# Re-split of picked and gathered tables, a new cross-engine step order, and spread-out weight loads

A Trainium2 kernel in raw Bass, reviewed for correctness before it was run.

## The reference

~~~python
import numpy as np
import jax
import jax.numpy as jnp
def _softmax(x, axis=-1):
    return jax.nn.softmax(x, axis=axis)
def _gelu(x):
    return jax.nn.gelu(x, approximate=True)
def _silu(x):
    return jax.nn.silu(x)
def _sigmoid(x):
    return jax.nn.sigmoid(x)
def _layernorm(x, axis=-1, eps=1e-05):
    m = jnp.mean(x, axis=axis, keepdims=True)
    v = jnp.var(x, axis=axis, keepdims=True)
    return (x - m) / jnp.sqrt(v + eps)
def _scatter_add(tgt, idx, src, axis=0):
    return tgt.at[idx].add(src)
def _segment_sum(src, seg, n):
    return jax.ops.segment_sum(src, seg, n)
kernel_name = 'mk_dlrm_tower_d1_rec_r8_1448eb'
def setup_inputs(seed: int=0):
    np.random.seed(seed)
    _w = jnp.asarray
    def _rec_inputs():
        import jax
        import jax.numpy as jnp
        _tk = jax.random.key(seed)
        ids = jnp.stack([jax.random.randint(jax.random.fold_in(_tk, 200 + f), (512,), 0, v, jnp.int32) for f, v in enumerate([12500, 125000, 12500, 12500, 12500, 1250, 1000, 12500, 1250, 12500, 1000, 1000, 1000, 12500, 1250, 12500, 1250, 12500, 1000, 1000, 1000, 1000, 1000, 1000, 1000, 1000])], axis=1)
        tbl_0 = 0.05 * jax.random.normal(jax.random.fold_in(_tk, 500 + 0), (12500, 128), jnp.float32)
        tbl_1 = 0.05 * jax.random.normal(jax.random.fold_in(_tk, 500 + 1), (125000, 128), jnp.float32)
        tbl_2 = 0.05 * jax.random.normal(jax.random.fold_in(_tk, 500 + 2), (12500, 128), jnp.float32)
        tbl_3 = 0.05 * jax.random.normal(jax.random.fold_in(_tk, 500 + 3), (12500, 128), jnp.float32)
        tbl_4 = 0.05 * jax.random.normal(jax.random.fold_in(_tk, 500 + 4), (12500, 128), jnp.float32)
        tbl_5 = 0.05 * jax.random.normal(jax.random.fold_in(_tk, 500 + 5), (1250, 128), jnp.float32)
        tbl_6 = 0.05 * jax.random.normal(jax.random.fold_in(_tk, 500 + 6), (1000, 128), jnp.float32)
        tbl_7 = 0.05 * jax.random.normal(jax.random.fold_in(_tk, 500 + 7), (12500, 128), jnp.float32)
        tbl_8 = 0.05 * jax.random.normal(jax.random.fold_in(_tk, 500 + 8), (1250, 128), jnp.float32)
        tbl_9 = 0.05 * jax.random.normal(jax.random.fold_in(_tk, 500 + 9), (12500, 128), jnp.float32)
        tbl_10 = 0.05 * jax.random.normal(jax.random.fold_in(_tk, 500 + 10), (1000, 128), jnp.float32)
        tbl_11 = 0.05 * jax.random.normal(jax.random.fold_in(_tk, 500 + 11), (1000, 128), jnp.float32)
        tbl_12 = 0.05 * jax.random.normal(jax.random.fold_in(_tk, 500 + 12), (1000, 128), jnp.float32)
        tbl_13 = 0.05 * jax.random.normal(jax.random.fold_in(_tk, 500 + 13), (12500, 128), jnp.float32)
        tbl_14 = 0.05 * jax.random.normal(jax.random.fold_in(_tk, 500 + 14), (1250, 128), jnp.float32)
        tbl_15 = 0.05 * jax.random.normal(jax.random.fold_in(_tk, 500 + 15), (12500, 128), jnp.float32)
        tbl_16 = 0.05 * jax.random.normal(jax.random.fold_in(_tk, 500 + 16), (1250, 128), jnp.float32)
        tbl_17 = 0.05 * jax.random.normal(jax.random.fold_in(_tk, 500 + 17), (12500, 128), jnp.float32)
        tbl_18 = 0.05 * jax.random.normal(jax.random.fold_in(_tk, 500 + 18), (1000, 128), jnp.float32)
        tbl_19 = 0.05 * jax.random.normal(jax.random.fold_in(_tk, 500 + 19), (1000, 128), jnp.float32)
        tbl_20 = 0.05 * jax.random.normal(jax.random.fold_in(_tk, 500 + 20), (1000, 128), jnp.float32)
        tbl_21 = 0.05 * jax.random.normal(jax.random.fold_in(_tk, 500 + 21), (1000, 128), jnp.float32)
        tbl_22 = 0.05 * jax.random.normal(jax.random.fold_in(_tk, 500 + 22), (1000, 128), jnp.float32)
        tbl_23 = 0.05 * jax.random.normal(jax.random.fold_in(_tk, 500 + 23), (1000, 128), jnp.float32)
        tbl_24 = 0.05 * jax.random.normal(jax.random.fold_in(_tk, 500 + 24), (1000, 128), jnp.float32)
        tbl_25 = 0.05 * jax.random.normal(jax.random.fold_in(_tk, 500 + 25), (1000, 128), jnp.float32)
        _rk = jax.random.fold_in(_tk, 7)
        r_dense_features = -0.000520686 + 1.00062 * jax.random.normal(jax.random.fold_in(_rk, 101), (512, 128), jnp.float32)
        W_top1 = 0.0405887 * jax.random.normal(jax.random.fold_in(_tk, 801), (607, 512), jnp.float32)
        W_top2 = 0.0441942 * jax.random.normal(jax.random.fold_in(_tk, 802), (512, 256), jnp.float32)
        W_top3 = 0.0625 * jax.random.normal(jax.random.fold_in(_tk, 803), (256, 1), jnp.float32)
        b_top1 = jnp.zeros((512,), jnp.float32)
        b_top2 = jnp.zeros((256,), jnp.float32)
        return (r_dense_features, ids, tbl_0, tbl_1, tbl_2, tbl_3, tbl_4, tbl_5, tbl_6, tbl_7, tbl_8, tbl_9, tbl_10, tbl_11, tbl_12, tbl_13, tbl_14, tbl_15, tbl_16, tbl_17, tbl_18, tbl_19, tbl_20, tbl_21, tbl_22, tbl_23, tbl_24, tbl_25, W_top1, b_top1, W_top2, b_top2, W_top3)
    r_dense_features, ids, tbl_0, tbl_1, tbl_2, tbl_3, tbl_4, tbl_5, tbl_6, tbl_7, tbl_8, tbl_9, tbl_10, tbl_11, tbl_12, tbl_13, tbl_14, tbl_15, tbl_16, tbl_17, tbl_18, tbl_19, tbl_20, tbl_21, tbl_22, tbl_23, tbl_24, tbl_25, W_top1, b_top1, W_top2, b_top2, W_top3 = _rec_inputs()
    def _L0_rec_setup():
        import jax, jax.numpy as jnp
        import numpy as np
        NUM_SPARSE = 26
        EMBED_DIM = 128
        BATCH = 2048
        key = jax.random.key(seed)
        k1, k2 = jax.random.split(key)
        dense_features = jax.random.normal(k1, (BATCH, EMBED_DIM), dtype=jnp.float32)
        sparse_features = jax.random.normal(k2, (BATCH, NUM_SPARSE, EMBED_DIM), dtype=jnp.float32)
        return {'dense_features': dense_features, 'sparse_features': sparse_features}
    _L0_rec_all = _L0_rec_setup()
    _L0_rec_in = {k: v for k, v in _L0_rec_all.items() if k in ()}
    del _L0_rec_all
    return {'r_dense_features': r_dense_features, 'ids': ids, 'tbl_0': tbl_0, 'tbl_1': tbl_1, 'tbl_2': tbl_2, 'tbl_3': tbl_3, 'tbl_4': tbl_4, 'tbl_5': tbl_5, 'tbl_6': tbl_6, 'tbl_7': tbl_7, 'tbl_8': tbl_8, 'tbl_9': tbl_9, 'tbl_10': tbl_10, 'tbl_11': tbl_11, 'tbl_12': tbl_12, 'tbl_13': tbl_13, 'tbl_14': tbl_14, 'tbl_15': tbl_15, 'tbl_16': tbl_16, 'tbl_17': tbl_17, 'tbl_18': tbl_18, 'tbl_19': tbl_19, 'tbl_20': tbl_20, 'tbl_21': tbl_21, 'tbl_22': tbl_22, 'tbl_23': tbl_23, 'tbl_24': tbl_24, 'tbl_25': tbl_25, 'W_top1': W_top1, 'b_top1': b_top1, 'W_top2': W_top2, 'b_top2': b_top2, 'W_top3': W_top3}
def reference(r_dense_features, ids, tbl_0, tbl_1, tbl_2, tbl_3, tbl_4, tbl_5, tbl_6, tbl_7, tbl_8, tbl_9, tbl_10, tbl_11, tbl_12, tbl_13, tbl_14, tbl_15, tbl_16, tbl_17, tbl_18, tbl_19, tbl_20, tbl_21, tbl_22, tbl_23, tbl_24, tbl_25, W_top1, b_top1, W_top2, b_top2, W_top3):
    import jax
    import jax.numpy as jnp
    def _L0_rec_ref(dense_features, sparse_features):
        import jax, jax.numpy as jnp
        import numpy as np
        NUM_SPARSE = 26
        EMBED_DIM = 128
        BATCH = 2048
        F = NUM_SPARSE + 1
        combined = jnp.concatenate([dense_features[:, None, :], sparse_features], axis=1)
        interactions = jnp.einsum('bfd,bgd->bfg', combined, combined)
        iu, ju = jnp.triu_indices(F, k=1)
        interactions_flat = interactions[:, iu, ju]
        return jnp.concatenate([dense_features, interactions_flat], axis=1)
    e = jnp.stack([tbl_0[ids[:, 0]], tbl_1[ids[:, 1]], tbl_2[ids[:, 2]], tbl_3[ids[:, 3]], tbl_4[ids[:, 4]], tbl_5[ids[:, 5]], tbl_6[ids[:, 6]], tbl_7[ids[:, 7]], tbl_8[ids[:, 8]], tbl_9[ids[:, 9]], tbl_10[ids[:, 10]], tbl_11[ids[:, 11]], tbl_12[ids[:, 12]], tbl_13[ids[:, 13]], tbl_14[ids[:, 14]], tbl_15[ids[:, 15]], tbl_16[ids[:, 16]], tbl_17[ids[:, 17]], tbl_18[ids[:, 18]], tbl_19[ids[:, 19]], tbl_20[ids[:, 20]], tbl_21[ids[:, 21]], tbl_22[ids[:, 22]], tbl_23[ids[:, 23]], tbl_24[ids[:, 24]], tbl_25[ids[:, 25]]], axis=1)
    z = _L0_rec_ref(r_dense_features, e)
    z = z.reshape(z.shape[0], -1)
    h = jnp.concatenate([z, r_dense_features], axis=1)
    h = jnp.maximum(h @ W_top1 + b_top1, 0.0)
    h = jnp.maximum(h @ W_top2 + b_top2, 0.0)
    y = h @ W_top3
    return y
_drawn_inputs = setup_inputs
def setup_inputs(seed=0):
    import zlib
    import numpy as np
    out = dict(_drawn_inputs(seed))
    spreads = {'b_top1': (0.0, 0.1), 'b_top2': (0.0, 0.1)}
    factors = {}
    for name, (base, spread) in spreads.items():
        noise = np.random.default_rng([zlib.crc32(name.encode()), seed]).standard_normal(out[name].shape)
        drawn = base * np.exp(spread * noise) if base else spread * noise
        out[name] = jnp.asarray(drawn.astype(out[name].dtype))
    for name, factor in factors.items():
        out[name] = (out[name] * factor).astype(out[name].dtype)
    return out
~~~

## The kernel before

This version passed the check below.

~~~python
from contextlib import ExitStack
import concourse.bass as bass
from concourse import mybir
F32 = mybir.dt.float32
F32R = mybir.dt.float32r
BF16 = mybir.dt.bfloat16
I32 = mybir.dt.int32
I16 = mybir.dt.int16
ALU = mybir.AluOpType
ACT = mybir.ActivationFunctionType
P = 128
BATCH = 512
EMB = 128
TABLES = 26
FEATS = TABLES + 1
SLOTS = 32
TILES = BATCH // P
QUADS = P // SLOTS
GROUPS = P // QUADS
PICKED_ALL = [19, 20, 21, 22, 23, 24, 25]
PICKED_LATE = [10, 11, 12]
LATE_TILE = 2
PICK_ROWS = 1000
EMB_TILES = 2
COL_RING = 2
RING = 2
CHUNKS = 8
SMALL_HOT = 4
PR = PICK_ROWS // CHUNKS
PR16 = PR // 16 * 16
TURN = 4
def feature_groups(tile):
    picked = {table + 1 for table in PICKED_ALL + (PICKED_LATE if tile >= LATE_TILE else [])}
    groups = []
    for f in range(1, FEATS):
        if f in picked:
            continue
        if groups and groups[-1][1] == f and f - groups[-1][0] < TURN:
            groups[-1] = (groups[-1][0], f + 1)
        else:
            groups.append((f, f + 1))
    return groups
TURNS = [(t, f0, f1) for t in range(TILES) for f0, f1 in feature_groups(t)]
TURNED_BY = [sum(t <= tile for t, _, _ in TURNS) for tile in range(TILES)]
EMB_ROWS = max(f1 for _, _, f1 in TURNS) - 1
PICK_TABLE = PICKED_ALL + PICKED_LATE
PICK_FROM = [0] * len(PICKED_ALL) + [LATE_TILE * P] * len(PICKED_LATE)
PICKED = len(PICK_TABLE)
PAIR_AT = [i * (FEATS - 1) - i * (i - 1) // 2 for i in range(FEATS)]
PAIRS = FEATS * (FEATS - 1) // 2
KC = -(-PAIRS // P)
KLAST = PAIRS - (KC - 1) * P
WEIGHT_LOADS = 6
H1 = 512
H2 = 256
N1 = H1 // P
N2 = H2 // P
GRAM_HALF = GROUPS // 2
DOT_ROWS = P // GROUPS
BANK_ROWS = DOT_ROWS * QUADS
FILLS = -(-FEATS // BANK_ROWS)
ORDER = [
    ("hot", 0), ("dense", 0), ("hot", 1), ("pick", 0), ("hot", 2), ("turn", 1), ("pick", 1), ("hot", 3),
    ("turn", 2), ("pick", 2), ("hot", 4), ("turn", 3), ("pick", 3), ("hot", 5), ("turn", 4), ("pick", 4),
    ("hot", 6), ("turn", 5), ("pick", 5), ("hot", 7), ("turn", 7), ("pick", 6), ("hot", 8), ("gram", 1),
    ("turn", 8), ("gram", 2), ("pick", 7), ("turn", 9), ("weights", 0), ("gram", 4), ("turn", 10),
    ("pick", 8), ("rows", 0), ("gram", 5), ("cols", 0), ("gram", 6), ("hot", 9), ("layer1", 1), ("gram", 7),
    ("layer1", 2), ("turn", 11), ("gram", 8), ("layer1", 4), ("rows", 1), ("turn", 12), ("layer2", 2),
    ("cols", 1), ("layer3", 0), ("pick", 9), ("turn", 13), ("layer1", 6), ("turn", 15), ("gram", 9),
    ("layer1", 7), ("gram", 10), ("layer1", 8), ("gram", 11), ("turn", 16), ("gram", 12), ("rows", 2),
    ("layer2", 4), ("cols", 2), ("layer3", 1), ("turn", 17), ("layer1", 10), ("turn", 18), ("layer1", 11),
    ("turn", 19), ("turn", 20), ("layer1", 12), ("gram", 16), ("layer2", 5), ("rows", 3), ("layer2", 6),
    ("cols", 3), ("layer3", 2), ("layer1", 16), ("layer2", 8), ("layer3", 3),
]
def dlrm_program(nc, dense, ids_rows, ids_cols, tables, w1, w2, small, out):
    with ExitStack() as ctx:
        def sb(name, shape, dt):
            return ctx.enter_context(nc.sbuf_tensor(name, shape, dt))
        def bank(name):
            return ctx.enter_context(nc.psum_tensor(name, [P, 512], F32))
        def sem(name):
            return ctx.enter_context(nc.semaphore(name))
        row_ids = sb("row_ids", [P, TILES, TABLES], I32)
        col_ids = sb("col_ids", [P, COL_RING, BATCH], I32)
        col_ids16 = sb("col_ids16", [P, COL_RING, BATCH], I16)
        chunk_row = sb("chunk_row", [P, CHUNKS], I32)
        chunk_rows = sb("chunk_rows", [P, CHUNKS, BATCH], I16)
        dense_sb = sb("dense_sb", [P, TILES, EMB], F32)
        emb = sb("emb", [P, EMB_TILES, EMB_ROWS, EMB], F32)
        embT = sb("embT", [P, BATCH, SLOTS], F32)
        denseT = sb("denseT", [P, BATCH], F32)
        ident = sb("ident", [P, P], F32)
        ones = sb("ones", [P, P], F32)
        table = sb("table", [P, RING, CHUNKS, EMB], F32)
        table_hi = sb("table_hi", [P, 2, CHUNKS, EMB], F32R)
        table_lo = sb("table_lo", [P, 2, CHUNKS, EMB], F32R)
        small_hot = sb("small_hot", [P, SMALL_HOT, BATCH], BF16)
        one_hot = sb("one_hot", [P, 2, CHUNKS, BATCH], F32R)
        dots_buf = [sb("dots_even", [P, FEATS, GROUPS], F32), sb("dots_odd", [P, FEATS, GROUPS], F32)]
        pairs = sb("pairs", [GROUPS, QUADS, PAIRS], F32)
        pairsT = sb("pairsT", [P, KC, P], F32)
        w1_sb = sb("w1_sb", [P, KC + 2, H1], F32)
        w1_dense = sb("w1_dense", [P, H1], F32)
        w2_sb = sb("w2_sb", [P, N1, H2], F32)
        small_sb = sb("small_sb", [P, N1 + N2 + N2], F32)
        h1 = sb("h1", [P, N1, P], F32)
        h2 = sb("h2", [P, N2, P], F32)
        y_sb = sb("y_sb", [P, TILES], F32)
        b1 = small_sb[:, 0:N1]
        b2 = small_sb[:, N1:N1 + N2]
        w3 = small_sb[:, N1 + N2:N1 + 2 * N2]
        turn_ps = [bank("turn_ps0"), bank("turn_ps1")]
        pick_ps = [bank("pick_ps0"), bank("pick_ps1")]
        gram_ps = [bank("gram_ps0"), bank("gram_ps1")]
        row_ps = [bank("row_ps0"), bank("row_ps1")]
        layer1_ps = pick_ps
        layer2_ps = pick_ps
        y_ps = pick_ps[0]
        row_ids_in = sem("row_ids_in")
        col_ids_in = [sem(f"col_ids_in{j}") for j in range(PICKED)]
        dense_in = sem("dense_in")
        weights_in = sem("weights_in")
        table_in = [sem(f"table_in{j}") for j in range(PICKED)]
        rows_in = [sem(f"rows_in{x}") for x in range(len(TURNS))]
        out_stored = sem("out_stored")
        ones_set = sem("ones_set")
        ident_set = sem("ident_set")
        chunk_row_set = sem("chunk_row_set")
        chunk_rows_set = [sem("chunk_rows_set_act"), sem("chunk_rows_set_dve")]
        ids16_set = sem("ids16_set")
        pads_set = [sem("pads_set_dve"), sem("pads_set_pool")]
        w1_dense_set = sem("w1_dense_set")
        hi_set = sem("hi_set")
        lo_set = sem("lo_set")
        hot_set = sem("hot_set")
        small_hot_set = sem("small_hot_set")
        hot_widened = sem("hot_widened")
        picked = sem("picked")
        picked_out = sem("picked_out")
        dense_turned = sem("dense_turned")
        dense_out = sem("dense_out")
        turned = sem("turned")
        turned_out = sem("turned_out")
        gram_done = sem("gram_done")
        gram_out = sem("gram_out")
        rows_done = sem("rows_done")
        rows_out = [sem("rows_out_dve"), sem("rows_out_act")]
        cols_done = sem("cols_done")
        cols_out = [sem("cols_out_dve"), sem("cols_out_act")]
        layer1_done = sem("layer1_done")
        layer1_out = [sem("layer1_out_act"), sem("layer1_out_dve")]
        layer2_done = sem("layer2_done")
        layer2_out = [sem("layer2_out_act"), sem("layer2_out_dve")]
        y_done = sem("y_done")
        y_out = sem("y_out")
        def row_views(i):
            part, at = i % DOT_ROWS * GROUPS, i // DOT_ROWS % QUADS * P
            src = row_ps[i // BANK_ROWS % 2][part:part + GROUPS, at:at + P].rearrange("p (q f) -> p q f", q=QUADS)
            return pairs[:, :, PAIR_AT[i]:PAIR_AT[i] + FEATS - 1 - i], src[:, :, i + 1:FEATS]
        def row_share(engine, fill):
            rows = range(fill * BANK_ROWS, min((fill + 1) * BANK_ROWS, FEATS - 1))
            return [i for i in rows if i % DOT_ROWS * 2 // DOT_ROWS == engine]
        def col_views(c):
            k = P if c < KC - 1 else KLAST
            return pairsT[0:k, c], row_ps[c // 2][0:k, c % 2 * P:(c % 2 + 1) * P]
        def chunk_row_at(c0, c1):
            return chunk_row[:, c0:c1].rearrange("p (c o) -> p c o", o=1).to_broadcast([P, c1 - c0, BATCH])
        block = ctx.enter_context(nc.Block())
        @block.sync
        def _(sp):
            sp.dma_start(row_ids[:], ids_rows).then_inc(row_ids_in, 16)
            for j in range(PICKED):
                if j >= COL_RING:
                    sp.wait_ge(ids16_set, j - COL_RING + 1)
                if j == 0:
                    sp.dma_start(dense_sb[:], dense).then_inc(dense_in, 16)
                s0 = PICK_FROM[j]
                sp.dma_start(col_ids[:, j % COL_RING, s0:], ids_cols[:, j, s0:]).then_inc(col_ids_in[j], 16)
                if j >= RING:
                    sp.wait_ge(lo_set, j - RING + 1)
                rows = tables[PICK_TABLE[j]].rearrange("(p c) d -> p c d", c=CHUNKS)
                sp.dma_start(table[0:PR16, j % RING], rows[0:PR16]).then_inc(table_in[j], 16)
                sp.dma_start(table[PR16:PR, j % RING], rows[PR16:PR]).then_inc(table_in[j], 16)
                if j == len(PICKED_ALL) - 1:
                    sp.dma_start(w1_sb[:, 0], w1[0:EMB]).then_inc(weights_in, 16)
                    sp.dma_start(w1_sb[:, 1], w1[EMB + PAIRS:]).then_inc(weights_in, 16)
                    sp.dma_start(w1_sb[:, 2:KC + 1], w1[EMB:EMB + (KC - 1) * P].rearrange("(c p) n -> p c n", p=P))\
                        .then_inc(weights_in, 16)
                    sp.dma_start(w1_sb[0:KLAST, KC + 1], w1[EMB + (KC - 1) * P:EMB + PAIRS]).then_inc(weights_in, 16)
                    sp.dma_start(w2_sb[:], w2.rearrange("(c p) n -> p c n", p=P)).then_inc(weights_in, 16)
                    sp.dma_start(small_sb[:], small).then_inc(weights_in, 16)
            sp.wait_ge(y_out, TILES)
            sp.dma_start(out, y_sb[:]).then_inc(out_stored, 16)
            sp.wait_ge(out_stored, 16)
        @block.gpsimd
        def _(pool):
            nc.gpsimd.iota(chunk_row[:], [[1, CHUNKS]], base=0, channel_multiplier=CHUNKS).then_inc(chunk_row_set, 1)
            pool.wait_ge(ones_set, 1)
            nc.gpsimd.affine_select(out=ident[:], in_=ones[:], compare_op=ALU.is_equal, fill=0.0, base=0,
                                    pattern=[[-1, P]], channel_multiplier=1).then_inc(ident_set, 1)
            nc.gpsimd.memset(embT[:, BATCH // 2:BATCH, FEATS:SLOTS], 0.0).then_inc(pads_set[1], 1)
            pool.wait_ge(row_ids_in, 16)
            for x, (t, f0, f1) in enumerate(TURNS):
                if t >= EMB_TILES:
                    old = max(o for o, (tile, g0, g1) in enumerate(TURNS) if tile == t - EMB_TILES and g0 < f1)
                    pool.wait_ge(turned, old + 1)
                for f in range(f0, f1):
                    pool.indirect_dma_start(
                        emb[:, t % EMB_TILES, f - 1], None, tables[f - 1],
                        bass.IndirectOffsetOnAxis(ap=row_ids[:, t, f - 1:f], axis=0)).then_inc(rows_in[x], 16)
        @block.tensor
        def _(pe):
            turns_made = 0
            def turn_until(n):
                nonlocal turns_made
                while turns_made < n:
                    x = turns_made
                    t, f0, f1 = TURNS[x]
                    pe.wait_ge(rows_in[x], 16 * (f1 - f0))
                    if x >= 2:
                        pe.wait_ge(turned_out, x - 1)
                    elif x == 0:
                        pe.wait_ge(dense_out, 2)
                    for f in range(f0, f1):
                        mm = pe.transpose(turn_ps[x % 2][:, (f - f0) * P:(f - f0 + 1) * P],
                                          emb[:, t % EMB_TILES, f - 1], ident[:])
                    mm.then_inc(turned, 1)
                    turns_made += 1
            def turn_dense(_):
                pe.wait_ge(ident_set, 1)
                pe.wait_ge(dense_in, 16)
                for t in range(TILES):
                    mm = pe.transpose(turn_ps[0][:, t * P:(t + 1) * P], dense_sb[:, t], ident[:])
                mm.then_inc(dense_turned, 1)
            tables_picked = 0
            tiles_done = 0
            def pick(j):
                nonlocal tables_picked
                pe.wait_ge(hi_set, j + 1)
                pe.wait_ge(hot_set, j + 1)
                if j >= 2:
                    pe.wait_ge(picked_out, j - 1)
                if tiles_done >= 1:
                    pe.wait_ge(y_out, tiles_done)
                s0 = PICK_FROM[j]
                order = [*range(SMALL_HOT, CHUNKS), *range(SMALL_HOT)]
                for n, part in enumerate([table_hi, table_lo]):
                    if n == 1:
                        pe.wait_ge(lo_set, j + 1)
                    for c in order:
                        if n == 0 and c == 0:
                            pe.wait_ge(hot_widened, j + 1)
                        mm = pe.matmul(pick_ps[j % 2][:, s0:], part[0:PR, j % 2, c], one_hot[0:PR, j % 2, c, s0:],
                                       start=(n == 0 and c == order[0]), stop=(n == 1 and c == order[-1]))
                mm.then_inc(picked, 1)
                tables_picked += 1
            quarters_made = 0
            def gram_until(n):
                nonlocal quarters_made
                while quarters_made < n:
                    t, quarter = quarters_made // 4, quarters_made % 4
                    half = quarter // 2
                    if quarter == 0:
                        pe.wait_ge(turned_out, TURNED_BY[t])
                        if t in (0, LATE_TILE):
                            pe.wait_ge(picked_out, PICKED if t == LATE_TILE else len(PICKED_ALL))
                        if t == 0:
                            pe.wait_ge(pads_set[0], 1)
                            pe.wait_ge(pads_set[1], 1)
                    if t >= 1 and quarter % 2 == 0:
                        pe.wait_ge(gram_out, 2 * (t - 1) + half + 1)
                    for g in range(quarter * GROUPS // 4, (quarter + 1) * GROUPS // 4):
                        at = g % GRAM_HALF * FEATS
                        for q in range(QUADS):
                            b = t * P + q * GROUPS + g
                            mm = pe.matmul(gram_ps[half][q * SLOTS:(q + 1) * SLOTS, at:at + FEATS],
                                           embT[:, b, :], embT[:, b, 0:FEATS], start=True, stop=True,
                                           tile_position=(0, q * SLOTS))
                    if quarter % 2 == 1:
                        mm.then_inc(gram_done, 1)
                    quarters_made += 1
            def rows(t):
                pe.wait_ge(gram_out, 2 * (t + 1))
                if t >= 1:
                    pe.wait_ge(cols_out[0], t)
                    pe.wait_ge(cols_out[1], t)
                dots = dots_buf[t % 2]
                for fill in range(FILLS):
                    if fill >= 2:
                        pe.wait_ge(rows_out[0], t * FILLS + fill - 1)
                        pe.wait_ge(rows_out[1], t * FILLS + fill - 1)
                    for n, i in enumerate(range(fill * BANK_ROWS, min((fill + 1) * BANK_ROWS, FEATS), DOT_ROWS)):
                        src = dots[:, i:min(i + DOT_ROWS, FEATS)].rearrange("p r g -> p (r g)")
                        mm = pe.transpose(row_ps[fill % 2][0:src.shape[1], n * P:(n + 1) * P], src, ident[:])
                    mm.then_inc(rows_done, 1)
            def cols(t):
                pe.wait_ge(rows_out[0], (t + 1) * FILLS)
                pe.wait_ge(rows_out[1], (t + 1) * FILLS)
                for c in range(KC):
                    k = P if c < KC - 1 else KLAST
                    for q in range(QUADS):
                        at = c % 2 * P + q * GROUPS
                        mm = pe.transpose(row_ps[c // 2][0:k, at:at + GROUPS], pairs[:, q, c * P:c * P + k],
                                          ident[0:GROUPS, 0:GROUPS])
                    if c != 0:
                        mm.then_inc(cols_done, 1)
            blocks_made = 0
            def layer1_until(n):
                nonlocal blocks_made
                while blocks_made < n:
                    t, block_of = blocks_made // N1, blocks_made % N1
                    if block_of == 0 and t == 0:
                        pe.wait_ge(w1_dense_set, 1)
                    if block_of == 0:
                        pe.wait_ge(picked_out, tables_picked)
                    if block_of == 0 and t >= 1:
                        pe.wait_ge(y_out, t)
                    dst = layer1_ps[block_of // 2][:, block_of % 2 * P:(block_of % 2 + 1) * P]
                    at = slice(block_of * P, (block_of + 1) * P)
                    pe.matmul(dst, w1_dense[:, at], denseT[:, t * P:(t + 1) * P], start=True, stop=False)
                    if block_of == 0:
                        pe.wait_ge(cols_out[0], t + 1)
                        pe.wait_ge(cols_out[1], t + 1)
                    for c in range(KC):
                        k = P if c < KC - 1 else KLAST
                        mm = pe.matmul(dst, w1_sb[0:k, 2 + c, at], pairsT[0:k, c], start=False, stop=(c == KC - 1))
                    if block_of % 2 == 1:
                        mm.then_inc(layer1_done, 1)
                    blocks_made += 1
            blocks2_made = 0
            def layer2_until(n):
                nonlocal blocks2_made
                while blocks2_made < n:
                    t, block_of = blocks2_made // N2, blocks2_made % N2
                    for c in range(N1):
                        if block_of == 0 and c % 2 == 0:
                            pe.wait_ge(layer1_out[c // 2], t + 1)
                        mm = pe.matmul(layer2_ps[block_of][:, 0:P], w2_sb[:, c, block_of * P:(block_of + 1) * P],
                                       h1[:, c], start=(c == 0), stop=(c == N1 - 1))
                    mm.then_inc(layer2_done, 1)
                    blocks2_made += 1
            def layer3(t):
                nonlocal tiles_done
                pe.wait_ge(layer2_out[0], t + 1)
                pe.wait_ge(layer2_out[1], t + 1)
                for c in range(N2):
                    mm = pe.matmul(y_ps[:, 0:1], h2[:, c], w3[:, c:c + 1], start=(c == 0), stop=(c == N2 - 1))
                mm.then_inc(y_done, 1)
                tiles_done += 1
            steps = {"dense": turn_dense, "pick": pick, "turn": turn_until, "gram": gram_until, "rows": rows, "cols": cols,
                     "layer1": layer1_until, "layer2": layer2_until, "layer3": layer3}
            for step, n in ORDER:
                if step in steps:
                    steps[step](n)
        @block.scalar
        def _(act):
            turns_out = 0
            def turn_until(n):
                nonlocal turns_out
                while turns_out < n:
                    x = turns_out
                    t, f0, f1 = TURNS[x]
                    src = turn_ps[x % 2][:, 0:(f1 - f0) * P].rearrange("p (f b) -> p f b", f=f1 - f0)
                    act.wait_ge(turned, x + 1)
                    nc.scalar.copy(embT[:, t * P:(t + 1) * P, f0:f1].rearrange("p b f -> p f b"),
                                   src).then_inc(turned_out, 1)
                    turns_out += 1
            def round_table(j):
                act.wait_ge(table_in[j], 32)
                if j >= 2:
                    act.wait_ge(picked, j - 1)
                nc.scalar.copy(table_hi[0:PR, j % 2], table[0:PR, j % RING]).then_inc(hi_set, 1)
            def narrow_ids(j):
                act.wait_ge(col_ids_in[j], 16)
                if j >= COL_RING:
                    act.wait_ge(hot_set, j - COL_RING + 1)
                nc.scalar.copy(col_ids16[:, j % COL_RING, PICK_FROM[j]:], col_ids[:, j % COL_RING, PICK_FROM[j]:]).then_inc(ids16_set, 1)
            def widen_hot(j):
                act.wait_ge(small_hot_set, j + 1)
                if j >= 2:
                    act.wait_ge(picked, j - 1)
                s0 = PICK_FROM[j]
                nc.scalar.copy(one_hot[0:PR, j % 2, 0:SMALL_HOT, s0:], small_hot[0:PR, :, s0:]).then_inc(hot_widened, 1)
            def move_dense(_):
                act.wait_ge(dense_turned, 1)
                nc.scalar.copy(denseT[:], turn_ps[0][:]).then_inc(dense_out, 1)
                nc.scalar.copy(embT[:, :, 0], turn_ps[0][:]).then_inc(dense_out, 1)
            def hot(j):
                round_table(j)
                widen_hot(j)
                if j + 1 < PICKED:
                    narrow_ids(j + 1)
            def pick(j):
                act.wait_ge(picked, j + 1)
                s0 = PICK_FROM[j]
                nc.scalar.copy(embT[:, s0:, PICK_TABLE[j] + 1], pick_ps[j % 2][:, s0:]).then_inc(picked_out, 1)
            def rows(t):
                if t >= 1:
                    act.wait_ge(cols_done, 2 * t)
                for fill in range(FILLS):
                    act.wait_ge(rows_done, t * FILLS + fill + 1)
                    for i in row_share(1, fill):
                        dst, src = row_views(i)
                        last = nc.scalar.copy(dst, src)
                    last.then_inc(rows_out[1], 1)
            def cols(t):
                act.wait_ge(cols_done, 2 * (t + 1))
                if t >= 1:
                    act.wait_ge(layer1_done, 2 * t)
                dst, src = col_views(KC - 1)
                nc.scalar.copy(dst, src).then_inc(cols_out[1], 1)
            layer1_moved = 0
            def layer1_until(n):
                nonlocal layer1_moved
                t = layer1_moved
                if n < t * N1 + N1 // 2:
                    return
                layer1_moved += 1
                if t == 0:
                    act.wait_ge(weights_in, 16 * WEIGHT_LOADS)
                act.wait_ge(layer1_done, 2 * t + 1)
                if t >= 1:
                    act.wait_ge(layer2_done, 2 * t)
                for n in range(2):
                    last = nc.scalar.activation(h1[:, n], layer1_ps[0][:, n * P:(n + 1) * P], ACT.Relu,
                                                bias=b1[:, n:n + 1])
                last.then_inc(layer1_out[0], 1)
            layer2_moved = 0
            def layer2_until(n):
                nonlocal layer2_moved
                t = layer2_moved
                if n < t * N2 + 1:
                    return
                layer2_moved += 1
                act.wait_ge(layer2_done, 2 * t + 1)
                if t >= 1:
                    act.wait_ge(y_done, t)
                nc.scalar.activation(h2[:, 0], layer2_ps[0][:, 0:P], ACT.Relu,
                                     bias=b2[:, 0:1]).then_inc(layer2_out[0], 1)
            act.wait_ge(chunk_row_set, 1)
            nc.scalar.copy(chunk_rows[:, 0:SMALL_HOT], chunk_row_at(0, SMALL_HOT)).then_inc(chunk_rows_set[0], 1)
            narrow_ids(0)
            steps = {"dense": move_dense, "hot": hot, "pick": pick, "turn": turn_until, "rows": rows, "cols": cols, "layer1": layer1_until,
                     "layer2": layer2_until}
            for step, n in ORDER:
                if step in steps:
                    steps[step](n)
        @block.vector
        def _(dve):
            nc.vector.memset(ones[:], 1.0).then_inc(ones_set, 1)
            nc.vector.memset(embT[:, 0:BATCH // 2, FEATS:SLOTS], 0.0).then_inc(pads_set[0], 1)
            dve.wait_ge(chunk_row_set, 1)
            nc.vector.tensor_copy(chunk_rows[:, SMALL_HOT:CHUNKS],
                                  chunk_row_at(SMALL_HOT, CHUNKS)).then_inc(chunk_rows_set[1], 1)
            dve.wait_ge(chunk_rows_set[0], 1)
            dve.wait_ge(chunk_rows_set[1], 1)
            def hot(j):
                s0 = PICK_FROM[j]
                ids = col_ids16[0:PR, j % COL_RING:j % COL_RING + 1, s0:]
                dve.wait_ge(ids16_set, j + 1)
                if j >= 1:
                    dve.wait_ge(hot_widened, j)
                nc.vector.tensor_tensor(small_hot[0:PR, :, s0:], chunk_rows[0:PR, 0:SMALL_HOT, s0:],
                                        ids.to_broadcast([PR, SMALL_HOT, BATCH - s0]),
                                        ALU.is_equal).then_inc(small_hot_set, 1)
                if j >= 2:
                    dve.wait_ge(picked, j - 1)
                nc.vector.tensor_tensor(one_hot[0:PR, j % 2, SMALL_HOT:CHUNKS, s0:],
                                        chunk_rows[0:PR, SMALL_HOT:CHUNKS, s0:],
                                        ids.to_broadcast([PR, CHUNKS - SMALL_HOT, BATCH - s0]),
                                        ALU.is_equal).then_inc(hot_set, 1)
                dve.wait_ge(hi_set, j + 1)
                nc.vector.tensor_tensor(table_lo[0:PR, j % 2], table[0:PR, j % RING],
                                        table_hi[0:PR, j % 2].bitcast(F32), ALU.subtract).then_inc(lo_set, 1)
            def weights(_):
                dve.wait_ge(weights_in, 16 * WEIGHT_LOADS)
                nc.vector.tensor_tensor(w1_dense[:], w1_sb[:, 0], w1_sb[:, 1], ALU.add).then_inc(w1_dense_set, 1)
            halves_out = 0
            def gram_until(quarters):
                nonlocal halves_out
                while halves_out < quarters // 2:
                    t, half = halves_out // 2, halves_out % 2
                    dve.wait_ge(gram_done, halves_out + 1)
                    if t >= 2:
                        dve.wait_ge(rows_done, (t - 1) * FILLS)
                    src = gram_ps[half][:, 0:GRAM_HALF * FEATS].rearrange("p (g f) -> p g f", f=FEATS)
                    at = half * GRAM_HALF
                    dst = dots_buf[t % 2][:, :, at:at + GRAM_HALF].rearrange("p f g -> p g f")
                    nc.vector.tensor_copy(dst, src).then_inc(gram_out, 1)
                    halves_out += 1
            def rows(t):
                if t >= 1:
                    dve.wait_ge(cols_done, 2 * t)
                for fill in range(FILLS):
                    dve.wait_ge(rows_done, t * FILLS + fill + 1)
                    for i in row_share(0, fill):
                        dst, src = row_views(i)
                        last = nc.vector.tensor_copy(dst, src)
                    last.then_inc(rows_out[0], 1)
            def cols(t):
                dve.wait_ge(cols_done, 2 * t + 1)
                if t >= 1:
                    dve.wait_ge(layer1_done, 2 * t)
                for c in range(KC - 1):
                    dst, src = col_views(c)
                    last = nc.vector.tensor_copy(dst, src)
                last.then_inc(cols_out[0], 1)
            layer1_moved = 0
            def layer1_until(n):
                nonlocal layer1_moved
                t = layer1_moved
                if n < (t + 1) * N1:
                    return
                layer1_moved += 1
                dve.wait_ge(layer1_done, 2 * (t + 1))
                if t >= 1:
                    dve.wait_ge(layer2_done, 2 * t)
                for n in range(2):
                    last = nc.vector.tensor_scalar(h1[:, n + 2], layer1_ps[1][:, n * P:(n + 1) * P],
                                                   b1[:, n + 2:n + 3], 0.0, ALU.add, ALU.max)
                last.then_inc(layer1_out[1], 1)
            layer2_moved = 0
            def layer2_until(n):
                nonlocal layer2_moved
                t = layer2_moved
                if n < (t + 1) * N2:
                    return
                layer2_moved += 1
                dve.wait_ge(layer2_done, 2 * (t + 1))
                if t >= 1:
                    dve.wait_ge(y_done, t)
                nc.vector.tensor_scalar(h2[:, 1], layer2_ps[1][:, 0:P], b2[:, 1:2], 0.0,
                                        ALU.add, ALU.max).then_inc(layer2_out[1], 1)
            def layer3(t):
                dve.wait_ge(y_done, t + 1)
                nc.vector.tensor_copy(y_sb[:, t:t + 1], y_ps[:, 0:1]).then_inc(y_out, 1)
            steps = {"hot": hot, "weights": weights, "gram": gram_until, "rows": rows, "cols": cols, "layer1": layer1_until, "layer2": layer2_until,
                     "layer3": layer3}
            for step, n in ORDER:
                if step in steps:
                    steps[step](n)
def kernel(**inputs):
    import numpy as np
    import concourse.bacc as bacc
    from concourse.bass_utils import run_bass_kernel_spmd
    nc = bacc.Bacc("TRN2", target_bir_lowering=False, num_devices=1)
    arrays = {}
    def dram(name, array):
        array = np.ascontiguousarray(array)
        arrays[name] = array
        return nc.dram_tensor(name, array.shape, mybir.dt.from_np(array.dtype), kind="ExternalInput").ap()
    ids = np.asarray(inputs["ids"])
    ids_rows = dram("ids_rows", ids.reshape(TILES, P, TABLES).transpose(1, 0, 2))
    ids_cols = dram("ids_cols", ids[:, PICK_TABLE].T.reshape(1, PICKED, BATCH)).to_broadcast([P, PICKED, BATCH])
    dense = dram("dense", inputs["r_dense_features"]).rearrange("(t p) d -> p t d", p=P)
    tables = [dram(f"tbl_{i}", inputs[f"tbl_{i}"]) for i in range(TABLES)]
    w1 = dram("w1", inputs["W_top1"])
    w2 = dram("w2", inputs["W_top2"])
    small = dram("small", np.concatenate([
        np.asarray(inputs["b_top1"]).reshape(N1, P).T,
        np.asarray(inputs["b_top2"]).reshape(N2, P).T,
        np.asarray(inputs["W_top3"]).reshape(N2, P).T], axis=1))
    y = nc.dram_tensor("y", (P, TILES), F32, kind="ExternalOutput").ap()
    dlrm_program(nc, dense, ids_rows, ids_cols, tables, w1, w2, small, y)
    result = run_bass_kernel_spmd(nc, [arrays], core_ids=[0])
    return np.ascontiguousarray(result.results[0]["y"].T).reshape(BATCH, 1)
~~~

## The change

The late one-hot "picked" set shrinks from tables 10, 11 and 12 to table 18 alone, so eight tables go through matmul selection instead of ten and the rest are gathered by row. `ORDER` is rewritten so that all picks finish before the first dense layer starts, with turns, grams and layers interleaved to suit. The six weight loads no longer sit in one burst. One follows each of table loads 1 to 6 on the sync queue, so they compete less with the table traffic.

~~~diff
--- before.py
+++ after.py
@@ -17,9 +17,9 @@
 TILES = BATCH // P
 QUADS = P // SLOTS
 GROUPS = P // QUADS
 PICKED_ALL = [19, 20, 21, 22, 23, 24, 25]
-PICKED_LATE = [10, 11, 12]
+PICKED_LATE = [18]
 LATE_TILE = 2
 PICK_ROWS = 1000
 EMB_TILES = 2
 COL_RING = 2
@@ -61,17 +61,17 @@
 FILLS = -(-FEATS // BANK_ROWS)
 ORDER = [
     ("hot", 0), ("dense", 0), ("hot", 1), ("pick", 0), ("hot", 2), ("turn", 1), ("pick", 1), ("hot", 3),
     ("turn", 2), ("pick", 2), ("hot", 4), ("turn", 3), ("pick", 3), ("hot", 5), ("turn", 4), ("pick", 4),
-    ("hot", 6), ("turn", 5), ("pick", 5), ("hot", 7), ("turn", 7), ("pick", 6), ("hot", 8), ("gram", 1),
-    ("turn", 8), ("gram", 2), ("pick", 7), ("turn", 9), ("weights", 0), ("gram", 4), ("turn", 10),
-    ("pick", 8), ("rows", 0), ("gram", 5), ("cols", 0), ("gram", 6), ("hot", 9), ("layer1", 1), ("gram", 7),
-    ("layer1", 2), ("turn", 11), ("gram", 8), ("layer1", 4), ("rows", 1), ("turn", 12), ("layer2", 2),
-    ("cols", 1), ("layer3", 0), ("pick", 9), ("turn", 13), ("layer1", 6), ("turn", 15), ("gram", 9),
-    ("layer1", 7), ("gram", 10), ("layer1", 8), ("gram", 11), ("turn", 16), ("gram", 12), ("rows", 2),
-    ("layer2", 4), ("cols", 2), ("layer3", 1), ("turn", 17), ("layer1", 10), ("turn", 18), ("layer1", 11),
-    ("turn", 19), ("turn", 20), ("layer1", 12), ("gram", 16), ("layer2", 5), ("rows", 3), ("layer2", 6),
-    ("cols", 3), ("layer3", 2), ("layer1", 16), ("layer2", 8), ("layer3", 3),
+    ("hot", 6), ("turn", 5), ("pick", 5), ("turn", 6), ("hot", 7), ("turn", 7), ("pick", 6), ("gram", 2),
+    ("turn", 8), ("pick", 7), ("turn", 9), ("gram", 4), ("weights", 0), ("turn", 10), ("rows", 0),
+    ("gram", 5), ("cols", 0), ("gram", 6), ("layer1", 1), ("gram", 7), ("layer1", 2), ("turn", 11),
+    ("gram", 8), ("layer1", 4), ("rows", 1), ("turn", 12), ("layer2", 2), ("cols", 1), ("layer3", 0),
+    ("turn", 13), ("layer1", 6), ("turn", 14), ("layer1", 7), ("turn", 15), ("gram", 9), ("layer1", 8),
+    ("gram", 12), ("rows", 2), ("layer2", 3), ("turn", 16), ("layer2", 4), ("cols", 2), ("layer3", 1),
+    ("turn", 17), ("layer1", 10), ("turn", 18), ("layer1", 11), ("turn", 19), ("turn", 20), ("layer1", 12),
+    ("gram", 16), ("layer2", 5), ("rows", 3), ("layer2", 6), ("cols", 3), ("layer3", 2), ("layer1", 16),
+    ("layer2", 8), ("layer3", 3),
 ]
 def dlrm_program(nc, dense, ids_rows, ids_cols, tables, w1, w2, small, out):
     with ExitStack() as ctx:
         def sb(name, shape, dt):
@@ -167,8 +167,15 @@
             return chunk_row[:, c0:c1].rearrange("p (c o) -> p c o", o=1).to_broadcast([P, c1 - c0, BATCH])
         block = ctx.enter_context(nc.Block())
         @block.sync
         def _(sp):
+            weight_loads = [
+                (w1_sb[:, 0], w1[0:EMB]),
+                (w1_sb[:, 1], w1[EMB + PAIRS:]),
+                (w1_sb[:, 2:KC + 1], w1[EMB:EMB + (KC - 1) * P].rearrange("(c p) n -> p c n", p=P)),
+                (w1_sb[0:KLAST, KC + 1], w1[EMB + (KC - 1) * P:EMB + PAIRS]),
+                (w2_sb[:], w2.rearrange("(c p) n -> p c n", p=P)),
+                (small_sb[:], small)]
             sp.dma_start(row_ids[:], ids_rows).then_inc(row_ids_in, 16)
             for j in range(PICKED):
                 if j >= COL_RING:
                     sp.wait_ge(ids16_set, j - COL_RING + 1)
@@ -180,16 +187,10 @@
                     sp.wait_ge(lo_set, j - RING + 1)
                 rows = tables[PICK_TABLE[j]].rearrange("(p c) d -> p c d", c=CHUNKS)
                 sp.dma_start(table[0:PR16, j % RING], rows[0:PR16]).then_inc(table_in[j], 16)
                 sp.dma_start(table[PR16:PR, j % RING], rows[PR16:PR]).then_inc(table_in[j], 16)
-                if j == len(PICKED_ALL) - 1:
-                    sp.dma_start(w1_sb[:, 0], w1[0:EMB]).then_inc(weights_in, 16)
-                    sp.dma_start(w1_sb[:, 1], w1[EMB + PAIRS:]).then_inc(weights_in, 16)
-                    sp.dma_start(w1_sb[:, 2:KC + 1], w1[EMB:EMB + (KC - 1) * P].rearrange("(c p) n -> p c n", p=P))\
-                        .then_inc(weights_in, 16)
-                    sp.dma_start(w1_sb[0:KLAST, KC + 1], w1[EMB + (KC - 1) * P:EMB + PAIRS]).then_inc(weights_in, 16)
-                    sp.dma_start(w2_sb[:], w2.rearrange("(c p) n -> p c n", p=P)).then_inc(weights_in, 16)
-                    sp.dma_start(small_sb[:], small).then_inc(weights_in, 16)
+                if 1 <= j <= len(weight_loads):
+                    sp.dma_start(*weight_loads[j - 1]).then_inc(weights_in, 16)
             sp.wait_ge(y_out, TILES)
             sp.dma_start(out, y_sb[:]).then_inc(out_stored, 16)
             sp.wait_ge(out_stored, 16)
         @block.gpsimd
~~~

## The check

The check is the build for the chip, then a run in the instruction-level simulator with its race detector on. The run must end, and the outputs must be finite and agree with the reference within bounds. The ways it can end:

A. it passes
B. a data race: two accesses to the same memory (SBUF, PSUM or DRAM) that nothing orders, a PSUM bank conflict among them
C. a semaphore race: a wait that different increments can meet, or an increment or clear that is not ordered with a wait and can change what the wait sees
D. deadlock or hang: instructions wait on each other for ever, whether the build finds the cycle, the simulator stops, or the run times out
E. NaN or inf turns up in an output or on the way
F. wrong values: finite, but they differ from the reference by more than the check allows
G. a read of memory that was never written or still holds another tile's data, or an access out of bounds
H. the build refuses the kernel: no space, an operand or instruction that the hardware rules do not allow, or a check of the builder such as low-precision accumulation
I. the chip stops the program with an error

## The review, before the run

**Derived constants.** Table 18 has 1000 rows, so `PICK_ROWS`, `CHUNKS` = 8, `PR` = 125 and `PR16` = 112 still fit.
- Tiles 0 and 1 turn features 1–19 as (1,5),(5,9),(9,13),(13,17),(17,20). Tiles 2 and 3 turn 1–18, the last group being (17,19).
- That gives 20 turns, `TURNED_BY` = [5,10,15,20] and `EMB_ROWS` = 19.
- Feature 19 comes from the gather for b < 256 and from `embT[:, s0:, PICK_TABLE[j] + 1]` with s0 = 256 for the rest, so no column is missed or written twice.

**ORDER coverage.** Hot 0–7, pick 0–7, turn 1–20 in single steps, gram to 16, rows and cols 0–3, layer1 to 16, layer2 to 8 and layer3 0–3 all appear. `narrow_ids(j + 1)` stops at 7.

**Weight loads (first suspicion).** `1 <= j <= len(weight_loads)` needs j = 6, and `PICKED` = 8 supplies it. Six loads give 96, which equals `16 * WEIGHT_LOADS`. Every wait asks for the full total, so no partial count can be met by the wrong load. PE sees the weights through `w1_dense_set`, raised after DVE waited for 96. ACT waits for 96 itself.

**Deadlock (the place that deserves the least trust is the new `ORDER`).** Each wait should point to an earlier step, or to a producer in the same step.
- `hot(j)` needs `picked` ≥ j−1: hot 7 follows pick 5, and hot 2 to hot 6 likewise follow pick j−2.
- SP's table 7 needs `lo_set` ≥ 6, raised in hot 5. ids16 for j = 7 is made at the end of ACT's hot 6.
- gram 2 needs `turned_out` ≥ 5 and `picked_out` ≥ 7, and follows turn 7 and pick 6. gram 5 follows turn 10. gram 9 follows turn 15 and needs `picked_out` ≥ 8, after pick 7. gram 16 follows turn 20.
- rows 0, 1, 2 and 3 follow gram 4, 8, 12 and 16. cols 1, 2 and 3 follow layer1 4, 8 and 12, as `layer1_done` ≥ 2t requires.
- layer1 6, 10 and 16 follow layer3 0, 1 and 2, as `y_out` ≥ t requires.

**One-move-per-call helpers.**
- ACT `layer1_until` fires at calls 2, 6, 10 and 16; DVE at 4, 8, 12 and 16.
- ACT `layer2_until` fires at 2, 3, 5 and 8; DVE at 2, 4, 6 and 8.
- No call is skipped, and each fires after PE has made its block. The split `layer2 3` / `layer2 4` waits on `layer1_out` ≥ 2, available after layer1 8.

**PSUM banks.** `pick_ps` is shared by picks, layers and y.
- All eight picks precede layer1 1, which waits `picked_out, tables_picked` = 8.
- layer2 reuses bank 0 after `layer1_out[0]` and bank 1 after `layer1_out[1]`. layer3 reuses bank 0 after both `layer2_out` waits, and the next layer1 waits on `y_out`.
- `turn_ps` is guarded by `turned_out` ≥ x−1, `gram_ps` by `gram_out`, and `row_ps` by `rows_out` and `cols_out`.
- ACT and DVE still read different partition quadrants of `row_ps`.

**SBUF reuse.**
- `emb`: the gather waits `turned, old + 1`. For (17,19) of tile 2, `old` = 4, which covers the (17,20) readers. Row 18 keeps old data in tiles 2 and 3 and is not read there.
- `embT`: pick 7 writes b ≥ 256 while gram reads tiles 0 and 1, so they are disjoint. Tile 2 waits for count 8.
- `dots_buf`: DVE waits `rows_done, (t - 1) * FILLS`, that is 2 and 4 for t = 2 and 3.
- `pairsT`, `h1` and `h2` are guarded by `layer1_done`, `layer2_done` and `y_done`.
- `small_hot`, `one_hot`, `table_hi` and `table_lo` keep their guards, with matching last indices.

**Indices and numerics.** `w1` rows split as 0–127, 128–383, 384–478 and 479–606, with the same destinations as before. Tables 10–12 are now gathered directly. Table 18 uses the hi/lo split already used for tables 19–25. SBUF size is unchanged and fewer semaphores are allocated.

Every suspicion closes on a wait or a count.

A 95%, B 1%, C 0.5%, D 1.5%, E 0.3%, F 0.7%, G 0.5%, H 0.3%, I 0.2%.

Forecast: A.

## The result

The version passed the check.

## Which parts matter

Each of these was run through the same check:

- the change without its part at lines 21 to 21 (from `PICKED_LATE = [10, 11, 12]`) of the kernel before: deadlocked ("DeadlockException: Deadlock detected! / simulate(): machine quiescent with 17 timeline(s) still parked — deadlock: /   core 0 I-107: parked on SemWait { wait: SyncWait { sync_type: semaphore, id: 179, ant_name: Some("y_out"), wait_mode: sem_ge_imm, wait_value: Some(4), wait_reg: None }, receive_overhead_ns: 0 }")
- the change without its part at lines 65 to 73 (from `("hot", 6), ("turn", 5), ("pick", 5), ("hot", 7), ("turn", 7), ("pick"`) of the kernel before: was refused by the build ("IndexError: list index out of range /   line 565, in kernel: dlrm_program(nc, dense, ids_rows, ids_cols, tables, w1, w2, small, y) /   line 212, in dlrm_program: @block.tensor")
- the change without its part at lines 184 to 191 (from `if j == len(PICKED_ALL) - 1:`) of the kernel before: passed the check

## Why

The change has three parts, and the runs with a part left out sort them. Two parts depend on each other and the third is free.

**Table list and step list must agree.** `PICKED` follows from `PICKED_LATE`, while `ORDER` is written by hand. With `[18]`, `PICKED` is 8, and `ORDER` holds `hot` and `pick` 0 to 7.

With the new `ORDER` but the old three late tables, the run deadlocked, with a wait parked on `y_out` at 4. In the code only SP's last wait, after its load loop, asks for 4. By count, the holder is PE. In `ORDER`, `("pick", 7)` is the last pick and stands before `("gram", 9)`. There tile 2 waits `picked_out` for `PICKED`, then 10, and only eight increments exist. Every step that would raise `y_out` further comes after it. The tool line shows only SP's end of this.

The reverse mix, old `ORDER` with table 18 alone, was refused with `list index out of range` in the tensor block. `("pick", 8)` reading `PICK_FROM[j]` in a list of eight explains it.

**Shared PSUM banks.** `layer1_ps = pick_ps`, so a pick must not fall inside a tile's dense layers. All eight picks precede `("layer1", 1)`, and block 0 waits `pe.wait_ge(picked_out, tables_picked)`. That wait is made only at block 0, and `pick` checks `y_out` only once `tiles_done >= 1`. Moving `("pick", 7)` between `("layer1", 1)` and `("layer1", 4)` would let PE write bank 1 for block 2 with nothing ordering it after ACT's copy of that pick (not run).

**Weights.** Six loads at j = 1 to 6 raise `weights_in` to 96, the total that ACT and DVE wait for. The Trainium skill, "DMA: Bandwidth & Descriptors", warns that a partial count on a shared semaphore does not show which transfer landed; here both wait for the full sum.

The sixth load follows table 6, whose load waits `lo_set` ≥ 5, raised in `hot(4)`. On DVE `("weights", 0)` comes after `("hot", 7)`, so no cycle forms. Before `("hot", 4)`, DVE would wait for 96 while SP waited for DVE (not run). The old burst with the other two parts kept also passed, so this check does not turn on the spread.

**Feature 19.** Tiles 0 and 1 gather it in group (17,20). Tiles 2 and 3 stop at (17,19), and pick 7 writes `embT[:, s0:, PICK_TABLE[j] + 1]` with s0 = 256. Both column and range come from the same lists, so neither a gap nor a double write appears. Tile 2's gram waits for all eight picks.

**One move per call.** ACT and DVE `layer1_until` and `layer2_until` move at most one tile per call. ACT's layer 1 fires at 2, 6, 10 and 16, and DVE's at 4, 8, 12 and 16. ACT's layer 2 fires at 2, 3, 5 and 8, and DVE's at 2, 4, 6 and 8. Dropping `("layer1", 12)` from `ORDER`, for example, would leave DVE three firings for four tiles, and PE would wait at `("layer2", 5)` for a third `layer1_out[1]` (not run).

**Not settled.** The runs do not test the interleaving step by step. They show that this `ORDER` ends, not how many neighbouring orders would. Nothing shown tells whether it is faster.

## On a chip

No chip run is shown, so the timing that the new order and the spread loads aim at is open. `rows` has ACT and DVE reading one bank of `row_ps` in different 32-partition quadrants, unchanged by this edit. The Trainium skill, "PSUM — Partial Sum Buffer", reports such accesses as clean on trn2, but that is not a measurement of this kernel.

## The review in hindsight

The forecast was right. What decided it was walking the hand-written `ORDER` against each wait with numbers: hot and pick 0 to 7 against `PICKED` = 8, gram 9 against `picked_out` ≥ 8, and the calls at which the one-move helpers fire. The runs with a part left out confirm that this is where the risk lay: mixing the old and new table list and step list gave a deadlock one way and a build refusal the other.

One link was left implicit. For the weights the review checked the count and who waits for it: "Six loads give 96, which equals `16 * WEIGHT_LOADS`." It did not say when SP can issue the sixth load, though its line on table 7 covers a later load of the same queue. The sixth load sits, as the whole old burst did, behind the j = 6 wait on `lo_set` ≥ 5, which DVE raises in `hot(4)`, and DVE also runs `weights`. Placing `("weights", 0)` after `("hot", 7)` in `ORDER` closes the point and could have been a line of the review.

## What to carry to other kernels

When a constant sets how many items exist and a hand-written schedule lists the steps, count both together: too few steps left a wait short and deadlocked here, and too many indexed past the end of a list. When one engine's queue of loads is re-spread, check the total that waiters ask for, and also that whatever the last load itself waits for is raised before the engine that raises it stops to wait for that total. When buffers change role along a schedule, check that no step of the earlier role falls inside the later one.
